# Tail of the edge-group loop: weighing of the last full group moved to GpSimd, and the short final group's work reordered on ScalarE, TensorE and VectorE

A Trainium2 kernel in raw Bass, reviewed for correctness before it was run.

## The reference

~~~python
import numpy as np
import jax
import jax.numpy as jnp
def _softmax(x, axis=-1):
    return jax.nn.softmax(x, axis=axis)
def _gelu(x):
    return jax.nn.gelu(x, approximate=True)
def _silu(x):
    return jax.nn.silu(x)
def _sigmoid(x):
    return jax.nn.sigmoid(x)
def _layernorm(x, axis=-1, eps=1e-05):
    m = jnp.mean(x, axis=axis, keepdims=True)
    v = jnp.var(x, axis=axis, keepdims=True)
    return (x - m) / jnp.sqrt(v + eps)
def _scatter_add(tgt, idx, src, axis=0):
    return tgt.at[idx].add(src)
def _segment_sum(src, seg, n):
    return jax.ops.segment_sum(src, seg, n)
kernel_name = 'mk_gnn_preln_d2_gnn_r32_e14020'
def setup_inputs(seed: int=0):
    np.random.seed(seed)
    _w = jnp.asarray
    def _rec_inputs():
        import jax
        import jax.numpy as jnp
        _gk = jax.random.key(seed)
        x = -0.0003713 + 1 * jax.random.normal(jax.random.fold_in(_gk, 1), (3125, 128), jnp.float32)
        _s = jax.random.randint(jax.random.fold_in(_gk, 2), (25000,), 0, 3125, jnp.int32)
        _d = jax.random.randint(jax.random.fold_in(_gk, 3), (25000,), 0, 3125, jnp.int32)
        _loop = jnp.arange(3125, dtype=jnp.int32)
        src = jnp.concatenate([_s, _d, _loop])
        dst = jnp.concatenate([_d, _s, _loop])
        _o = jnp.argsort(dst, stable=True)
        src = src[_o]
        dst = dst[_o]
        edge_attr_32 = 0.000196303 + 1.00016 * jax.random.normal(jax.random.fold_in(_gk, 11), (53125, 32), jnp.float32)
        return (x, src, dst, edge_attr_32)
    x, src, dst, edge_attr_32 = _rec_inputs()
    def _L0_gnn_setup():
        import jax, jax.numpy as jnp
        import numpy as np
        HEADS = 8
        NEG_SLOPE = 0.2
        N_NODES = 3125
        N_EDGES = 50000
        C_IN = 128
        OUT_CH = 16
        key = jax.random.key(seed)
        k1, k2, k3, k4 = jax.random.split(key, 4)
        x = jax.random.normal(k1, (N_NODES, C_IN), dtype=jnp.float32)
        edge_index = jax.random.randint(k2, (2, N_EDGES), 0, N_NODES, dtype=jnp.int64)
        W = jax.random.normal(k3, (HEADS * OUT_CH, C_IN), dtype=jnp.float32) * 0.05
        att = jax.random.normal(k4, (2 * HEADS * OUT_CH,), dtype=jnp.float32) * 0.1
        bias = jnp.zeros((HEADS * OUT_CH,), dtype=jnp.float32)
        return {'x': x, 'W': W, 'att': att, 'bias': bias, 'edge_index': edge_index}
    _L0_gnn_all = _L0_gnn_setup()
    _L0_gnn_in = {k: v for k, v in _L0_gnn_all.items() if k in ('W', 'att', 'bias')}
    del _L0_gnn_all
    def _L1_gnn_setup():
        import jax, jax.numpy as jnp
        import numpy as np
        import math
        N_NODES = 50000
        N_EDGES = 25000
        D = 128
        H = 8
        HD = D // H
        ED = 32
        key = jax.random.key(seed)
        ks = jax.random.split(key, 16)
        s = 1.0 / math.sqrt(D)
        se = 1.0 / math.sqrt(ED)
        return {'x': jax.random.normal(ks[0], (N_NODES, D), jnp.float32), 'edge_index': jax.random.randint(ks[1], (2, N_EDGES), 0, N_NODES, jnp.int64), 'edge_attr': jax.random.normal(ks[2], (N_EDGES, ED), jnp.float32), 'Wq': jax.random.normal(ks[3], (D, D), jnp.float32) * s, 'bq': jnp.zeros((D,), jnp.float32), 'Wk': jax.random.normal(ks[4], (D, D), jnp.float32) * s, 'bk': jnp.zeros((D,), jnp.float32), 'Wv': jax.random.normal(ks[5], (D, D), jnp.float32) * s, 'bv': jnp.zeros((D,), jnp.float32), 'We': jax.random.normal(ks[6], (ED, H), jnp.float32) * se, 'be': jnp.zeros((H,), jnp.float32), 'Wo': jax.random.normal(ks[7], (D, D), jnp.float32) * s, 'bo': jnp.zeros((D,), jnp.float32), 'gamma': jnp.ones((D,), jnp.float32), 'beta': jnp.zeros((D,), jnp.float32)}
    _L1_gnn_all = _L1_gnn_setup()
    _L1_gnn_in = {k: v for k, v in _L1_gnn_all.items() if k in ('Wq', 'bq', 'Wk', 'bk', 'Wv', 'bv', 'We', 'be', 'Wo', 'bo', 'gamma', 'beta')}
    del _L1_gnn_all
    return {'x': x, 'src': src, 'dst': dst, 'edge_attr_32': edge_attr_32, 'L0_gnn_W': _L0_gnn_in['W'], 'L0_gnn_att': _L0_gnn_in['att'], 'L0_gnn_bias': _L0_gnn_in['bias'], 'L1_gnn_Wq': _L1_gnn_in['Wq'], 'L1_gnn_bq': _L1_gnn_in['bq'], 'L1_gnn_Wk': _L1_gnn_in['Wk'], 'L1_gnn_bk': _L1_gnn_in['bk'], 'L1_gnn_Wv': _L1_gnn_in['Wv'], 'L1_gnn_bv': _L1_gnn_in['bv'], 'L1_gnn_We': _L1_gnn_in['We'], 'L1_gnn_be': _L1_gnn_in['be'], 'L1_gnn_Wo': _L1_gnn_in['Wo'], 'L1_gnn_bo': _L1_gnn_in['bo'], 'L1_gnn_gamma': _L1_gnn_in['gamma'], 'L1_gnn_beta': _L1_gnn_in['beta']}
def reference(x, src, dst, edge_attr_32, L0_gnn_W, L0_gnn_att, L0_gnn_bias, L1_gnn_Wq, L1_gnn_bq, L1_gnn_Wk, L1_gnn_bk, L1_gnn_Wv, L1_gnn_bv, L1_gnn_We, L1_gnn_be, L1_gnn_Wo, L1_gnn_bo, L1_gnn_gamma, L1_gnn_beta):
    import jax
    import jax.numpy as jnp
    def _L0_gnn_ref(x, W, att, bias, edge_index):
        import jax, jax.numpy as jnp
        import numpy as np
        HEADS = 8
        NEG_SLOPE = 0.2
        N_NODES = 3125
        N_EDGES = 50000
        C_IN = 128
        OUT_CH = 16
        N = x.shape[0]
        HF = W.shape[0]
        H, F = (HEADS, HF // HEADS)
        loops = jnp.arange(N, dtype=edge_index.dtype)
        src = jnp.concatenate([edge_index[0], loops])
        dst = jnp.concatenate([edge_index[1], loops])
        h = (x @ W.T).reshape(N, H, F)
        att_src, att_dst = att.reshape(2, H, F)
        a_src = jnp.einsum('nhf,hf->nh', h, att_src)
        a_dst = jnp.einsum('nhf,hf->nh', h, att_dst)
        e = a_src[src] + a_dst[dst]
        e = jnp.where(e >= 0, e, NEG_SLOPE * e)
        m = jax.ops.segment_max(e, dst, num_segments=N)
        p = jnp.exp(e - m[dst])
        denom = jax.ops.segment_sum(p, dst, num_segments=N)
        alpha = p / denom[dst]
        msg = alpha[:, :, None] * h[src]
        out = jax.ops.segment_sum(msg, dst, num_segments=N)
        return out.reshape(N, HF) + bias
    def _L1_gnn_ref(x, edge_index, edge_attr, Wq, bq, Wk, bk, Wv, bv, We, be, Wo, bo, gamma, beta):
        import jax, jax.numpy as jnp
        import numpy as np
        import math
        N_NODES = 50000
        N_EDGES = 25000
        D = 128
        H = 8
        HD = D // H
        ED = 32
        n = x.shape[0]
        residual = x
        q = (x @ Wq + bq).reshape(n, H, HD)
        k = (x @ Wk + bk).reshape(n, H, HD)
        v = (x @ Wv + bv).reshape(n, H, HD)
        src = edge_index[0]
        dst = edge_index[1]
        score = jnp.einsum('ehd,ehd->eh', q[dst], k[src]) / math.sqrt(HD)
        score = score + edge_attr @ We + be
        m = jax.ops.segment_max(score, dst, num_segments=n)
        exp_s = jnp.exp(score - m[dst])
        ssum = jax.ops.segment_sum(exp_s, dst, num_segments=n)
        attn = exp_s / (ssum[dst] + 1e-08)
        msg = attn[..., None] * v[src]
        out = jax.ops.segment_sum(msg, dst, num_segments=n)
        out = out.reshape(n, D) @ Wo + bo
        h = out + residual
        mu = h.mean(-1, keepdims=True)
        var = ((h - mu) ** 2).mean(-1, keepdims=True)
        return (h - mu) / jnp.sqrt(var + 1e-05) * gamma + beta
    edge_index = jnp.stack([src, dst])
    h = jnp.maximum(_layernorm(x, axis=-1), 0.0)
    x = x + _L0_gnn_ref(h, L0_gnn_W, L0_gnn_att, L0_gnn_bias, edge_index)
    h = jnp.maximum(_layernorm(x, axis=-1), 0.0)
    x = x + _L1_gnn_ref(h, edge_index, edge_attr_32, L1_gnn_Wq, L1_gnn_bq, L1_gnn_Wk, L1_gnn_bk, L1_gnn_Wv, L1_gnn_bv, L1_gnn_We, L1_gnn_be, L1_gnn_Wo, L1_gnn_bo, L1_gnn_gamma, L1_gnn_beta)
    return x
_drawn_inputs = setup_inputs
def setup_inputs(seed=0):
    import zlib
    import numpy as np
    out = dict(_drawn_inputs(seed))
    spreads = {'L0_gnn_bias': (0.0, 0.1),
     'L1_gnn_bq': (0.0, 0.8),
     'L1_gnn_bk': (0.0, 0.8),
     'L1_gnn_bv': (0.0, 0.1),
     'L1_gnn_be': (0.0, 0.8),
     'L1_gnn_bo': (0.0, 0.1),
     'L1_gnn_gamma': (1.0, 0.2),
     'L1_gnn_beta': (0.0, 0.1)}
    factors = {'L0_gnn_att': 4.966}
    for name, (base, spread) in spreads.items():
        noise = np.random.default_rng([zlib.crc32(name.encode()), seed]).standard_normal(out[name].shape)
        drawn = base * np.exp(spread * noise) if base else spread * noise
        out[name] = jnp.asarray(drawn.astype(out[name].dtype))
    for name, factor in factors.items():
        out[name] = (out[name] * factor).astype(out[name].dtype)
    return out
~~~

## The kernel before

This version passed the check below.

Parts that the change does not touch are left out, as marked.

~~~python
from contextlib import ExitStack
import concourse.bass as bass
from concourse import mybir
F32 = mybir.dt.float32
BF16 = mybir.dt.bfloat16
I32 = mybir.dt.int32
ALU = mybir.AluOpType
ACT = mybir.ActivationFunctionType
AX = mybir.AxisListType
NODES, EDGES, F, ED, H = 3125, 53125, 128, 32, 8
DH = F // H
P = 128
BN = 125
BLOCKS = NODES // BN
TILES = -(-EDGES // P)
FULL = EDGES // P
REST = EDGES - FULL * P
GV = P // H
GROUPS = -(-(TILES + BLOCKS - 1) // GV)
VISITS = GROUPS * GV
USED = TILES + BLOCKS - 1
LASTQ = -(-(USED - (GROUPS - 1) * GV) // (P // 32))
QUARTERS = 4 * (GROUPS - 1) + LASTQ
SUMMED = QUARTERS * 4
UNROLL = 3
QV = 4
VP = 112
VK = VISITS // VP
GK = VP // GV
SLOT = DH + 2
W0 = F + H
W1 = 2 * F
ROW = 2 * P + 2
ATTR_C = 16
AG = -(-TILES // ATTR_C)
PAD_DST = 4000
BIG = float(2 ** 100)
LOW = -BIG
SLOPE = 0.2
CHUNKS = [(s, min(3, BLOCKS - s)) for s in range(0, BLOCKS, 3)]
PAIRS = -(-BLOCKS // 2)
FOURS = -(-BLOCKS // 4)
NORM_CHUNKS = 3
KV_BEHIND = 3
FAR = 10000.0
X_PARTS = [(0, 1), (1, 3), (3, 6), (6, len(CHUNKS))]
# ... lines 47 to 49 left out
def gnn_kernel(nc, x, src, dst, edge_attr, w0, att, bias0, wq, bq, wk, bk, wv, bv, we, be, wo, bo, gamma,
               beta, out):
    ctx = ExitStack()
    def sb(name, shape, dt=F32):
        return ctx.enter_context(nc.sbuf_tensor(name, shape, dt))
    def sem(name):
        return ctx.enter_context(nc.semaphore(name))
# ... lines 57 to 62 left out
    with ctx:
        edge_rows = nc.dram_tensor("edge_rows", (TILES + 1, ROW), I32, kind="Internal").ap()
        bias_rows = nc.dram_tensor("bias_rows", (TILES + 1, P * H), F32, kind="Internal").ap()
        attr_tail = nc.dram_tensor("attr_tail", (AG * ATTR_C, ED), F32, kind="Internal").ap()
        table0 = nc.dram_tensor("table0", (NODES, W0), F32, kind="Internal").ap()
        table1 = nc.dram_tensor("table1", (NODES, W1), F32, kind="Internal").ap()
# ... lines 69 to 79 left out
        G = sb("G", [P, UNROLL, GV, W1])
# ... lines 81 to 90 left out
        S = sb("S", [P, UNROLL, GV, BN])
        ST_ = sb("ST", [P, GV, P])
        ST = ST_[0:BN, :, :]
        ST_b = ST_[0:BN, :, :].rearrange("p v e -> p (v e)").bitcast(BF16)[:, 0:GV * P].rearrange("p (v e) -> p v e", v=GV)
        PV = sb("PV", [P, GV, H, SLOT])
# ... lines 96 to 134 left out
        FR = sb("FR", [P, 2, P])
        RH = sb("RH", [P, 2, GV])
        D = sb("D", [H, UNROLL, 2, GV + 1])
        CCM = sb("CCM", [P, 2, GV])
        CC = sb("CC", [P, 2])
        FF = sb("FF", [P, P])
        MM = sb("MM", [P, P])
        DD = sb("DD", [P, 2, P])
        EP = sb("EP", [P, 2, P])
        PS = sb("PS", [P, P])
        DF = sb("DF", [H, 2])
        R8 = sb("R8", [H, H])
        OHF = sb("OHF", [H, BN])
        AL = sb("AL", [BN, H])
# ... lines 149 to 162 left out
        FL = sb("FL", [TILES // QV, 2, QV])
# ... lines 164 to 169 left out
        WA = sb("WA", [P, F + 2 * H])
# ... lines 171 to 179 left out
        bank = [ctx.enter_context(nc.psum_tensor(f"bank{i}", [P, 512], F32)) for i in range(8)]
# ... lines 181 to 207 left out
        NODE_SEMS = ("halves", "xc", "std", "inverse", "scales", "hn", "hT_ps", "hT", "feat", "feat_out", "feat_done")
        LOOP_SEMS = dict(S_ready=QUARTERS, distances=QUARTERS, t_done=QUARTERS, st_ready=QUARTERS, expanded=QUARTERS, qk_done=0,
# ... lines 210 to 223 left out
        L = [Layer(0), Layer(1)]
# ... lines 225 to 227 left out
        NODE_SEMS = NODE_SEMS[:6]
        F_ = Layer("f")
# ... lines 230 to 245 left out
        def _(sp):
# ... lines 247 to 272 left out
            for k, b in enumerate((bias0, bq, bk, bv, bo, gamma, beta)):
                sp.dma_start(rowv[:, k, :], b.rearrange("(a f) -> a f", a=1).to_broadcast([BN, F])).then_inc(s_w, 16)
                if k % 2:
                    table_rows(3 + k // 2)
            sp.dma_start(be_r[:, :], be.rearrange("(a f) -> a f", a=1).to_broadcast([P, H])).then_inc(s_w, 16)
            for n in range(6, len(CHUNKS)):
                table_rows(n)
# ... lines 280 to 284 left out
            sp.wait_ge(s_tail, 32)
            sp.wait_ge(s_penfree, -(-GROUPS // 3))
            def step(g, u, i, new, mid, old):
                if not has_attr(g, new):
                    return
                wait(sp, a_T, g - UNROLL + 1)
                to = attr_in[:, u, :]
                for lo, hi in ((0, 112), (112, 127)):
# ... lines 293 to 317 left out
        def _(pool):
# ... lines 319 to 347 left out
            then(pool.affine_select(out=Rep4, in_=Rep4, compare_op=ALU.not_equal, fill=1.0,
                                    base=0, pattern=[[-GV, GK], [-1, GV], [0, H]], channel_multiplier=1))
            for t, w, k in ((headmask, H, DH), (Vsel, GV, H)):
                then(pool.affine_select(out=t[:, :], in_=ones[:, 0:w], compare_op=ALU.is_ge, fill=0.0,
                                        base=0, pattern=[[-k, w]], channel_multiplier=1))
                then(pool.affine_select(out=t[:, :], in_=t[:, :], compare_op=ALU.is_ge, fill=0.0,
                                        base=k - 1, pattern=[[k, w]], channel_multiplier=-1))
            pool.sem_inc(s_const, 1)
            pool.wait_ge(s_er, 160)
            pool.wait_ge(s_tidx, 1)
            for k in range(VK):
                pool.indirect_dma_start(rows_i[:, k, :], None, edge_rows,
                                        bass.IndirectOffsetOnAxis(ap=tidx[:, k:k + 1], axis=0)).then_inc(s_rows, 16)
            pool.memset(acc[:, :, :], 0.0).then_inc(s_acc0, 1)
            def gathers(n, table, w):
                s = L[n]
                for g in range(GROUPS):
                    u = g % UNROLL
                    for j in range(quarters(g)):
                        if n == 1 and g == UNROLL - 1 and j == 0:
                            pool.wait_ge(s_ebt, VK * H)
                        wait(pool, s["pv_ready"], 4 * (g - UNROLL) + j + 1)
                        for v in range(QV * j, QV * j + QV):
                            pool.indirect_dma_start(
                                G[:, u, v, 0:w], None, table,
                                bass.IndirectOffsetOnAxis(ap=idx_all[:, g * GV + v:g * GV + v + 1], axis=0)
                            ).then_inc(s_gath[u][j], 16)
            pool.wait_ge(s_idx0, 1)
            pool.wait_ge(s_tab[0], 16 * len(CHUNKS))
            gathers(0, table0, W0)
            pool.wait_ge(s_ebout, 16)
            pool.wait_ge(s_bz, 16)
            wait(pool, L[0]["pv_ready"], 4 * (GROUPS - 1))
            for k in range(VK):
                pool.indirect_dma_start(bias_v[:, k, :, :].rearrange("p e h -> p (e h)"), None, bias_rows,
                                        bass.IndirectOffsetOnAxis(ap=tidx[:, k:k + 1], axis=0)).then_inc(s_ebin, 16)
            wait(pool, L[1]["halves"], len(CHUNKS))
            pool.memset(acc[:, :, :], 0.0).then_inc(s_acc0, 1)
            pool.wait_ge(s_tab[1], 16 * PAIRS)
            gathers(1, table1, W1)
        @block.scalar
        def _(act):
            act.dma_start(w0n[:, :], w0).then_inc(s_w0, 16)
            for k in range(2):
                act.dma_start(attc[:, k:k + 1], att.rearrange("(t p a) -> t p a", p=P, a=1)[k]).then_inc(s_w0, 16)
            act.dma_start(edge_rows[0:FULL, 0:P], src[0:FULL * P].rearrange("(t c) -> t c", c=P)).then_inc(s_er, 16)
            act.dma_start(edge_rows[1:FULL, P:ROW],
                          bass.AP(tensor=dst.tensor, offset=P - 1, ap=[[P, FULL - 1], [1, P + 2]])).then_inc(s_er, 16)
            act.wait_ge(s_const, 1)
            act.dma_start(edge_rows[0:1, P + 1:ROW], dst[0:P + 1].rearrange("(a c) -> a c", a=1)).then_inc(s_er, 16)
            act.dma_start(edge_rows[FULL:FULL + 1, 0:REST], src[FULL * P:EDGES].rearrange("(a c) -> a c", a=1)).then_inc(s_er, 16)
            act.dma_start(edge_rows[FULL:FULL + 1, P:P + 1 + REST],
# ... lines 400 to 407 left out
            act.wait_ge(s_wps, 2)
            act.activation(WA[:, 0:F], sm[:, 0:F], ACT.Copy).then_inc(s_wc, 1)
            act.activation(WA[:, F:F + 2 * H], sm[:, F:F + 2 * H], ACT.Copy).then_inc(s_wc, 1)
            def spread(s, c):
                wait(act, s["xc"], c + 1)
# ... lines 413 to 420 left out
            def features0(n):
                b0, nb = CHUNKS[n]
                wait(act, L[0]["feat"], n + 1)
                got = ex[n % 2][0:BN, 0:nb * (F + 2 * H)].rearrange("p (b f) -> p b f", b=nb)
                act.activation(h0[:, b0:b0 + nb, :], got[:, :, 0:W0], ACT.Copy).then_inc(L[0].sem["feat_out"], 1)
                act.activation(nd[:, b0:b0 + nb, 0:H], got[:, :, W0:W0 + H], ACT.Copy).then_inc(L[0].sem["feat_done"], 1)
            for k in range(len(CHUNKS) + 3):
                if k < len(CHUNKS):
# ... lines 429 to 433 left out
            act.wait_ge(s_vt, 2)
            act.activation(idx_all[:, 0:VISITS], tp[0][:, 0:VISITS], ACT.Copy).then_inc(s_vte, 1)
            act.activation(lid[:, :], tp[1][:, 0:VISITS], ACT.Copy).then_inc(s_vte, 1)
            act.wait_ge(s_vte, 2)
            act.sem_inc(s_idx0, 1)
            act.wait_ge(s_vt, 3)
            for k, w in enumerate((H * SLOT, F, 3 * 2 * H)):
                act.activation(offs[k], ex[0][0:1, 0:VISITS], ACT.Copy, scale=float(w)).then_inc(s_vte, 1)
            act.wait_ge(s_vt, 4)
            for k in range(2):
                to = chain_pen[:, k, :].rearrange("p (g v) -> p g v", v=GV)
                act.activation(to[:, :, ::-1] if k else to, bank[4 + k][0:H, 0:VISITS].rearrange("p (g v) -> p g v", v=GV),
                               ACT.Copy, scale=BIG).then_inc(s_vte, 1)
            act.wait_ge(s_vt, 5)
            act.activation(first_lid[:, :], sm[0:H, 256:256 + GROUPS], ACT.Copy).then_inc(s_vte, 1)
            for c in range(-(-GROUPS // 3)):
                ng = min(3, GROUPS - 3 * c)
                act.wait_ge(s_pent, c + 1)
                wait(act, s_penfree, c - 1)
                act.activation(prod[:, c % 2, 0:ng * (P + 2)], ms[c % 2][:, 0:ng * (P + 2)], ACT.Copy,
                               scale=BIG).then_inc(s_pene, 1)
            def layer(n):
                s = L[n]
                pen_f = pen[:, :, :].rearrange("p g e -> p (g e)")
                def evac(g, j):
                    wait(act, s["t_done"], 4 * g + j + 1)
                    wait(act, s["expanded"], 4 * (g - 1) + j + 1)
                    act.activation((ST if n else ST_b)[:, QV * j:QV * j + QV, :],
                                   tp[j % 2][0:BN, :].rearrange("p (v e) -> p v e", v=QV), ACT.Copy).then_inc(s.sem["st_ready"], 1)
                def one_hot(g, u, j):
                    wait(act, s["mm_done"], GV * (g - UNROLL + 1))
                    for v in range(QV * j, QV * j + QV):
                        last = act.activation(S[:, u, v, :], iota_n[:, 0:BN], ACT.Abs,
                                              bias=lid[:, bass.ds(g * GV + v, 1)], scale=-1.0)
                    last.then_inc(s.sem["distances"], 1)
                    wait(act, s["distances"], 4 * g + j + 1)
                    act.activation(S[:, u, QV * j:QV * j + QV, :], S[:, u, QV * j:QV * j + QV, :], ACT.Relu,
                                   bias=ones[:, 0:1], scale=-1.0).then_inc(s.sem["S_ready"], 1)
                def step(g, u, i, new, mid, old):
                    q = g - 1
                    k = 2 - n
                    if new:
                        one_hot(g, u, 0)
                    if mid and n == 0:
                        wait(act, s["scoreT"], q + 1)
                        wait(act, s["dd_ready"], 2 * q)
                        act.activation(esT[:, :], sT[:, P:2 * P], ACT.Copy).then_inc(s.sem["esT_ready"], 1)
                    if new:
                        for j in range(new):
                            if j + 1 < new:
                                one_hot(g, u, j + 1)
                            evac(g, j)
                    if mid:
                        wait(act, s["dd_ready"], k * (q + 1))
                        wait(act, s["pT"], q)
                        act.activation(EP[:, 0:k, :], DD[:, 0:k, :], ACT.Exp).then_inc(s.sem["p_ready"], 1)
                    if new:
                        if n == 0:
                            wait(act, s["expanded"], 4 * g + new)
                            wait(act, s["scoreT"], g)
                            wait(act, s["score_parts"], g)
                            act.activation(es[:, :, :, :], ex[0][:, 0:GV * 2 * H].rearrange("p (v k h) -> p k v h", k=2, h=H), ACT.Copy).then_inc(s.sem["es_ready"], 1)
                        if n == 0 and has_attr(g, new):
                            wait(act, a_T, g + 1)
                            wait(act, a_mm, g)
                            act.activation(attrT[:, :], ex[1][:, :], ACT.Copy).then_inc(a_Te, 1)
                    if mid:
                        wait(act, s["al_mm"], q + 1)
                        wait(act, s["rescaled"], q)
                        act.activation(AL[:, :], sm[0:BN, 128:128 + H], ACT.Exp).then_inc(s.sem["al_ready"], 1)
                    if new:
                        wait(act, s["m_done"], g - UNROLL + 1)
                        if n == 0:
                            wait(act, s["ps_ready"], g - UNROLL + 1)
                        act.activation(pcur[:, u, :], pen_f[:, bass.ds(g * (P + 1), P + 1)], ACT.Copy).then_inc(s.sem["pcur_ready"], 1)
                    if mid:
                        wait(act, s["pT"], q + 1)
                        wait(act, s["mm_done"], GV * q)
                        act.activation(PV[:, :, :, DH:DH + k].rearrange("p v h k -> p (v h) k"),
                                       sT[:, 2 * P:(2 + k) * P].rearrange("p (k c) -> p c k", k=k), ACT.Copy).then_inc(s.sem["pcols"], 1)
                    if n == 0 and has_attr(g, new):
                        wait(act, a_mm, g + 1)
                        act.activation(eb_nat[:, bass.ds(g * (ATTR_C * H), ATTR_C * H)], sm[:, 256:256 + ATTR_C * H],
                                       ACT.Copy).then_inc(a_out, 1)
                run_groups(step)
            act.wait_ge(s_penfree, -(-GROUPS // 3))
            layer(0)
            for k in range(len(CHUNKS) + 1):
                if k < len(CHUNKS):
                    spread(L[1], k)
                if k:
                    normalised(L[1], k - 1, hn, xs, ACT.Relu)
                    b0, nb = CHUNKS[k - 1]
                    wait(act, L[1]["hT_ps"], k)
                    act.activation(HT_all[:, b0 * BN:(b0 + nb) * BN], tp[(k - 1) % 2][:, 0:nb * BN], ACT.Copy).then_inc(L[1].sem["hT"], 1)
            for h in range(H):
                act.wait_ge(s_ebt, VK * (h + 1))
# ... lines 531 to 533 left out
            def msgs_transposed(n):
                act.wait_ge(s_fT, n + 1)
                wait(act, s_fo, n - 1)
                nb = CHUNKS[n][1]
                act.activation(HT[:, n % 2, 0:nb * BN], tp[n % 2][:, 0:nb * BN], ACT.Copy).then_inc(s_fTe, 1)
            for k in range(len(CHUNKS) + 3):
                if k < len(CHUNKS):
# ... lines 541 to 546 left out
        def _(pe):
# ... lines 548 to 594 left out
            pe.wait_ge(s_vte, 2)
            pe.matmul(sm[0:H, 256:256 + GROUPS], E0[:, :], lid[:, 0:VISITS:GV], start=True, stop=True).then_inc(s_vt, 1)
            pe.wait_ge(s_const, 3)
            pe.wait_ge(s_vte, 7)
# ... lines 599 to 605 left out
            def layer(n):
# ... lines 607 to 609 left out
                def one_hot_T(g, u, j):
# ... lines 611 to 614 left out
                    last.then_inc(s.sem["t_done"], 1)
                def expand(g, j):
                    wait(pe, s["st_ready"], 4 * g + j + 1)
                    if n:
                        wait(pe, s["qk_done"], 4 * g + j - 1)
                    elif j == 0:
                        wait(pe, s["es_ready"], g)
                    for k in range(QV):
                        v = QV * j + k
# ... lines 624 to 627 left out
                        for part in range(3):
                            last = pe.matmul(ex[0][:, v * 2 * H:(v + 1) * 2 * H], ST_b[:, v, :],
                                             nodes[:, bass.ds(off + part * 2 * H, 2 * H)], start=part == 0, stop=part == 2)
                    last.then_inc(s.sem["expanded"], 1)
                def sums(g, u, p):
                    r, ur = g - 2, (u + 1) % UNROLL
                    if p == 0:
                        wait(pe, s["pcols"], r + 1)
                    if p % 2 == 0:
                        wait(pe, s["pv_ready"], 4 * r + p // 2 + 1)
                    wait(pe, s["acc_added"], GV * r + 2 * p - 2)
                    for k in range(2):
# ... lines 640 to 642 left out
                def step(g, u, i, new, mid, old):
                    q = g - 1
                    if mid:
                        wait(pe, s["scores_ready"], q + 1)
                        wait(pe, s["pcols"], q)
                        wait(pe, s["dd_ready"], (2 - n) * q)
                        if n == 0:
                            wait(pe, s["es_ready"], q + 1)
                            wait(pe, s["esT_ready"], q)
                            pe.transpose(sT[:, P:2 * P], es[:, 1, :, :].rearrange("p v h -> p (v h)"), ident[:, :])
                        pe.transpose(sT[:, 0:P], sc[:, :, :].rearrange("p v h -> p (v h)"), ident[:, :]).then_inc(s.sem["scoreT"], 1)
                    if new:
                        pe.load(regs, offs[1 if n else 2][:, bass.ds(g * GV, GV)])
                        one_hot_T(g, u, 0)
                    if 2 * old > 0:
                        sums(g, u, 0)
                    if mid:
                        wait(pe, s["rh_ready"], q + 1)
                        wait(pe, s["x_done"], q)
                        wait(pe, s["u_done"], q)
                        wait(pe, s["al_ready"], q)
                        if n == 0:
                            wait(pe, a_out, attr_done(q))
                        pe.matmul(sm[0:H, 0:2 * GV], Hsel[:, :], RH[:, :, :].rearrange("p k v -> p (k v)"),
                                  start=True, stop=True).then_inc(s.sem["hop1"], 1)
                    if 2 * old > 1:
                        sums(g, u, 1)
                    if new:
                        one_hot_T(g, u, 1)
                    if mid:
                        wait(pe, s["x_done"], q + 1)
                        wait(pe, s["u_done"], q + 1)
                        wait(pe, s["carry"], q + 1)
                        wait(pe, s["cc_mul"], q)
                        d = D[:, (u + 2) % UNROLL, :, :]
                        for k in range(2):
                            last = pe.matmul(sm[:, 64 + GV * k:64 + GV * k + GV], HselT[:, :, :].rearrange("p v h -> p (v h)"),
                                             d[:, k, k:k + GV], start=True, stop=True)
                        last.then_inc(s.sem["hop2"], 1)
                    if 2 * old > 2:
                        sums(g, u, 2)
                    if new > 2:
                        one_hot_T(g, u, 2)
                    if 2 * old > 3:
                        sums(g, u, 3)
                    if new:
                        expand(g, 0)
                        expand(g, 1)
                    if new > 3:
                        one_hot_T(g, u, 3)
                    if 2 * old > 4:
                        sums(g, u, 4)
                    if new > 2:
                        expand(g, 2)
                    if 2 * old > 5:
                        sums(g, u, 5)
                    if new > 3:
                        expand(g, 3)
                    if 2 * old > 6:
                        sums(g, u, 6)
                    if n == 0 and has_attr(g, new):
                        pe.wait_ge(s_attr[u], 48 * (i + 1))
                        wait(pe, a_Te, g)
                        for k in range(QV):
                            last = pe.transpose(ex[1][:, k * P:k * P + P], attr_in[:, u, k * P:k * P + P], ident[:, :])
                        last.then_inc(a_T, 1)
                    if mid:
# ... lines 710 to 716 left out
                        pe.matmul(sm[0:BN, 128:128 + H], OHF[:, :], R8[:, :], start=True, stop=True).then_inc(s.sem["al_mm"], 1)
                    if 2 * old > 7:
                        sums(g, u, 7)
                    if n == 0 and has_attr(g, new):
                        wait(pe, a_Te, g + 1)
                        wait(pe, a_out, g)
# ... lines 723 to 778 left out
        def _(ve):
# ... lines 780 to 822 left out
            for k in range(2):
                ve.tensor_scalar(attblk[:, k * H:k * H + H], headmask[:, :], attc[:, k:k + 1], None, op0=ALU.mult).then_inc(s_v, 1)
            n_v[0] += 2
            ve.wait_ge(s_v, n_v[0])
# ... lines 827 to 842 left out
            def shifts(s, c):
                wait(ve, s["inverse"], c + 1)
                b0, nb = CHUNKS[c]
                ve.scalar_tensor_tensor(st[:, 1, b0:b0 + nb], mv[:, b0:b0 + nb, 0], -1.0, st[:, 5, b0:b0 + nb],
                                        op0=ALU.mult, op1=ALU.mult).then_inc(s.sem["scales"], 1)
            def transposed0(n):
                wait(ve, L[0]["hT_ps"], n + 1)
# ... lines 850 to 906 left out
            ve.tensor_reduce(Hsel[:, :], ident[:, :].rearrange("p (v h) -> p h v", h=H), AX.X, ALU.add).then_inc(s_v, 1)
            ve.tensor_scalar(Wqkv[:, 0:F], Wqkv[:, 0:F], DH ** -0.5, None, op0=ALU.mult).then_inc(s_v, 1)
            n_v[0] += 2
            then(ve.tensor_scalar(rowv[:, 1, :], rowv[:, 1, :], DH ** -0.5, None, op0=ALU.mult))
            for c in range(-(-GROUPS // 3)):
# ... lines 912 to 914 left out
                ve.tensor_tensor(pen[:, 3 * c:3 * c + ng, :], d[:, :, 0:P + 1], d[:, :, 1:P + 2], ALU.subtract).then_inc(s_penfree, 1)
            ve.wait_ge(s_penfree, -(-GROUPS // 3))
            ve.wait_ge(s_vte, 8)
            ve.wait_ge(s_bz, 16)
            def layer(n):
# ... lines 920 to 922 left out
                def step(g, u, i, new, mid, old):
# ... lines 924 to 930 left out
                    def load_offsets(k):
                        if old:
                            half = regs[k * GV // 2:(k + 1) * GV // 2]
                            ve.load(half, offs[0][:, bass.ds(r * GV + k * (GV // 2), GV // 2)])
                            off.extend(ve.snap(x, min_val=0, max_val=(BLOCKS - 1) * H * SLOT) for x in half)
                    def qk_product(j):
                        if j >= new or n == 0:
                            return
                        ve.wait_ge(s_gath[u][j], gathered(n, u, j, i))
                        wait(ve, s["expanded"], 4 * g + j + 1)
                        wait(ve, s["score_parts"], 4 * g + j - 1)
                        ve.tensor_tensor(prod[:, j % 2, :].rearrange("p (v f) -> p v f", v=QV),
                                         ex[j % 2][:, :].rearrange("p (v f) -> p v f", v=QV),
                                         G[:, u, QV * j:QV * j + QV, 0:F], ALU.mult).then_inc(s.sem["qk_done"], 1)
                    def qk_sum(j):
                        if j >= new or n == 0:
                            return
                        wait(ve, s["qk_done"], 4 * g + j + 1)
                        wait(ve, s["scores_ready"], g)
                        ve.tensor_reduce(raw[:, QV * j:QV * j + QV, :].rearrange("p v h -> p (v h)"),
                                         prod[:, j % 2, :].rearrange("p (c d) -> p c d", d=DH), AX.X,
                                         ALU.add).then_inc(s.sem["score_parts"], 1)
                    def add_rows():
                        if not mid or (isinstance(g, int) and q >= BLOCKS):
                            return
                        for to, row in ((xs, 0),) if n == 0 else ((hn, 4), (xs, 6)):
                            block = to[:, :, :].rearrange("p b f -> p (b f)")[:, bass.ds(q * F, F)]
                            ve.tensor_tensor(block, block, rowv[:, row, :], ALU.add).then_inc(s.sem["rows_added"], 1)
                    def score_sum():
                        if not new or n == 1:
                            return
                        for j in range(new):
                            ve.wait_ge(s_gath[u][j], gathered(n, u, j, i))
                        wait(ve, s["es_ready"], g + 1)
                        wait(ve, s["scores_ready"], g)
                        ve.tensor_tensor(raw[:, :, :], es[:, 0, :, :],
                                         G[:, u, :, F:W0], ALU.add).then_inc(s.sem["score_parts"], 1)
                    def scores():
                        if not new:
                            return
                        wait(ve, s["score_parts"], 4 * g + new if n else g + 1)
                        wait(ve, s["scoreT"], g)
                        if n == 0:
                            ve.scalar_tensor_tensor(sc[:, :, :], raw[:, :, :], SLOPE, raw[:, :, :], op0=ALU.mult,
# ... lines 975 to 979 left out
                    def loop_max():
                        if not mid or n == 1:
                            return
                        wait(ve, s["scoreT"], q + 1)
                        wait(ve, s["esT_ready"], q + 1)
                        wait(ve, s["f_done"], q)
                        ve.tensor_tensor(smax[:, :], sT[:, 0:P], esT[:, :], ALU.max).then_inc(s.sem["smax_ready"], 1)
                    def edge_scans():
# ... lines 988 to 992 left out
                        else:
                            wait(ve, s["scoreT"], q + 1)
                        wait(ve, s["rh_ready"], q)
                        ve.tensor_tensor_scan(FR[:, 0, :], p0, score, LOW, ALU.add, ALU.max).then_inc(s.sem["edge_scans"], 1)
                        ve.tensor_tensor_scan(FR[:, 1, :], p1[:, ::-1], score[:, ::-1], LOW, ALU.add, ALU.max).then_inc(s.sem["edge_scans"], 1)
                    def edge_maxima():
# ... lines 999 to 1002 left out
                        ve.tensor_tensor(RH[:, :, :], Vsel[:, :].unsqueeze(1).to_broadcast([P, 2, GV]),
                                         FR[:, :, P - 1:P].to_broadcast([P, 2, GV]), ALU.mult).then_inc(s.sem["rh_ready"], 1)
                    def visit_scans():
                        if not mid:
# ... lines 1007 to 1019 left out
                    def outer_maxima():
# ... lines 1021 to 1024 left out
                        ve.tensor_tensor(CCM[:, :, :], sm[:, 64:64 + 2 * GV].rearrange("p (k v) -> p k v", k=2),
                                         Vsel[:, :].unsqueeze(1).to_broadcast([P, 2, GV]), ALU.mult).then_inc(s.sem["cc_mul"], 1)
                    def outer_columns():
                        if not mid:
# ... lines 1029 to 1055 left out
                        wait(ve, s["r8_ready"], q)
                        ve.tensor_tensor(DF[:, 0:1], CC[0:H, 0:1], MM[0:H, 0:1], ALU.subtract).then_inc(s.sem["df"], 1)
                        ve.tensor_scalar(OHF[:, :], iota_n[0:H, 0:BN], first_lid[:, bass.ds(q, 1)], None, op0=ALU.is_equal).then_inc(s.sem["ohf_ready"], 1)
                    def shrink():
                        if not mid:
                            return
                        wait(ve, s["df"], 2 * q + 1)
                        ve.tensor_scalar(DF[:, 1:2], DF[:, 0:1], 0.0, -200.0, op0=ALU.min, op1=ALU.max).then_inc(s.sem["df"], 1)
                    def shrink_heads():
                        if not mid:
                            return
                        wait(ve, s["df"], 2 * q + 2)
                        wait(ve, s["al_mm"], q)
                        ve.tensor_scalar(R8[:, :], ident[0:H, 0:H], DF[:, 1:2], None, op0=ALU.mult).then_inc(s.sem["r8_ready"], 1)
                    def loop_weights():
                        if not mid or n == 1:
                            return
                        wait(ve, s["p_ready"], q + 1)
                        wait(ve, s["pT"], q)
                        ve.scalar_tensor_tensor(PS[:, :], p0, 0.0, EP[:, 1, :], op0=ALU.is_lt, op1=ALU.mult).then_inc(s.sem["ps_ready"], 1)
                    def weigh(j):
                        if j >= old:
                            return
                        wait(ve, s["pcols"], r + 1)
                        wait(ve, s["mm_done"], GV * r)
                        c0 = F if n else 0
                        rows = G[:, ur, QV * j:QV * j + QV, c0:c0 + F].rearrange("p v (h d) -> p v h d", h=H)
                        ve.tensor_tensor(PV[:, QV * j:QV * j + QV, :, 0:DH], rows,
                                         PV[:, QV * j:QV * j + QV, :, DH:DH + 1].to_broadcast([P, QV, H, DH]), ALU.mult).then_inc(s.sem["pv_ready"], 1)
                    def rescale():
                        if not old:
                            return
                        wait(ve, s["al_ready"], r + 1)
                        wait(ve, s["acc_added"], GV * r)
                        a = acc_f[:, bass.ds(off[0], H * SLOT)].rearrange("p (h k) -> p h k", h=H)
                        ve.tensor_tensor(a, a, AL[:, :].unsqueeze(2).to_broadcast([BN, H, SLOT]), ALU.mult).then_inc(s.sem["rescaled"], 1)
                    def add(v):
                        if v >= old * QV:
                            return
                        if v == 0:
                            wait(ve, s["rescaled"], r + 1)
                        if v % 2 == 0:
                            wait(ve, s["mm_done"], GV * r + v + 2)
# ... lines 1099 to 1107 left out
                    edge_scans()
                    rescale()
                    edge_maxima()
                    add(0)
                    visit_scans()
                    add(1)
                    carry()
                    add(2)
                    weigh(2)
                    outer_maxima()
                    add(3)
                    outer_columns()
                    add(4)
                    forward_maxima()
                    add(5)
                    node_maxima()
                    add(6)
                    differences()
                    weigh(3)
                    add(7)
                    shrink()
                    qk_product(0)
                    add(8)
                    shrink_heads()
                    qk_sum(0)
                    add(9)
                    qk_product(1)
                    add(10)
                    loop_weights()
                    qk_sum(1)
                    add(11)
                    qk_product(2)
                    add(12)
                    qk_sum(2)
                    add(13)
                    qk_product(3)
                    score_sum()
                    add(14)
                    qk_sum(3)
                    add(15)
                    scores()
                    add_rows()
                run_groups(step)
                wait(ve, s["acc_added"], SUMMED)
            layer(0)
            accs = acc[:, :, :].rearrange("p b (h k) -> p b h k", h=H)
            lsum, pself = accs[:, :, :, DH], accs[:, :, :, DH + 1]
            def flat(t):
                return t.rearrange("p b (h d) -> p b h d", d=DH)
            accm = accs[:, :, :, 0:DH]
            def part_of(k):
                last = CHUNKS[min(k + NORM_CHUNKS, len(CHUNKS)) - 1]
# ... lines 1160 to 1202 left out
            for i in range(FOURS):
                nb = min(4, BLOCKS - 4 * i)
                ve.wait_ge(s_qmm, i + 1)
                ve.tensor_tensor(q_sb[:, 4 * i:4 * i + nb, :], node_bank(i)[0:BN, 0:nb * F].rearrange("p (b f) -> p b f", b=nb),
                                 rowv[:, 1, :].unsqueeze(1).to_broadcast([BN, nb, F]), ALU.add).then_inc(s_q, 1)
            ve.wait_ge(s_q, FOURS)
            then(ve.memset(D[:, :, :, :], LOW))
# ... lines 1210 to 1214 left out
            def messages(c):
# ... lines 1216 to 1221 left out
                ve.tensor_tensor(flat(work2[:, b, :]), accm[:, b, :, :], nst[:, 1, b, :].unsqueeze(3).to_broadcast([BN, nb, H, DH]),
                                 ALU.mult).then_inc(s_fin_on, 1)
            def outcome(c):
                b0, nb = CHUNKS[c]
                b = slice(b0, b0 + nb)
                wait(ve, F_["hn"], c + 1)
                ve.tensor_tensor(work[:, b, :], work[:, b, :], rowv[:, 5, :].unsqueeze(1).to_broadcast([BN, nb, F]),
                                 ALU.mult).then_inc(s_gain, 1)
                ve.wait_ge(s_gain, c + 1)
                ve.tensor_tensor(work[:, b, :], work[:, b, :], xs[:, b, :], ALU.add).then_inc(s_res, 1)
# ... lines 1232 to 1249 left out
_INS = ['x', 'src', 'dst', 'edge_attr_32', 'L0_gnn_W', 'L0_gnn_att', 'L0_gnn_bias', 'L1_gnn_Wq', 'L1_gnn_bq',
        'L1_gnn_Wk', 'L1_gnn_bk', 'L1_gnn_Wv', 'L1_gnn_bv', 'L1_gnn_We', 'L1_gnn_be', 'L1_gnn_Wo', 'L1_gnn_bo',
        'L1_gnn_gamma', 'L1_gnn_beta']
_OUTS = [((3125, 128), 'float32')]
def kernel(**inputs):
# ... lines 1255 to 1260 left out
    for name in _INS:
        a = _np.ascontiguousarray(inputs[name])
        arrays[f"in_{name}_dram"] = a
        args.append(nc.dram_tensor(f"in_{name}_dram", a.shape, _mybir.dt.from_np(a.dtype), kind="ExternalInput").ap())
    for i, (shape, dtype) in enumerate(_OUTS):
        dt = _mybir.dt.from_np(_np.dtype(dtype))
        args.append(nc.dram_tensor(f"out_{i}_dram", shape, dt, kind="ExternalOutput").ap())
# ... lines 1268 to 1272 left out
~~~

## The change

The change shortens the drain of the grouped edge loop. VectorE no longer multiplies the gathered rows by their softmax weights for group `GROUPS - 2`. GpSimd, idle once its gathers are issued, does those four quarter products and signals `pv_ready` in VectorE's place. For the short final group (`new == LASTQ`), TensorE expands earlier, ScalarE copies the loop parts before the exponentials, and VectorE finishes the scores before the remaining accumulator additions, so that the last softmax chain starts sooner.

~~~diff
--- before.py
+++ after.py
@@ -371,11 +371,23 @@
                             pool.indirect_dma_start(
                                 G[:, u, v, 0:w], None, table,
                                 bass.IndirectOffsetOnAxis(ap=idx_all[:, g * GV + v:g * GV + v + 1], axis=0)
                             ).then_inc(s_gath[u][j], 16)
+            def weigh_last_full_group(n):
+                s = L[n]
+                r = GROUPS - 2
+                u = r % UNROLL
+                c0 = F if n else 0
+                wait(pool, s["pcols"], r + 1)
+                for j in range(GV // QV):
+                    rows = G[:, u, QV * j:QV * j + QV, c0:c0 + F].rearrange("p v (h d) -> p v h d", h=H)
+                    pool.tensor_tensor(PV[:, QV * j:QV * j + QV, :, 0:DH], rows,
+                                       PV[:, QV * j:QV * j + QV, :, DH:DH + 1].to_broadcast([P, QV, H, DH]),
+                                       ALU.mult).then_inc(s.sem["pv_ready"], 1)
             pool.wait_ge(s_idx0, 1)
             pool.wait_ge(s_tab[0], 16 * len(CHUNKS))
             gathers(0, table0, W0)
+            weigh_last_full_group(0)
             pool.wait_ge(s_ebout, 16)
             pool.wait_ge(s_bz, 16)
             wait(pool, L[0]["pv_ready"], 4 * (GROUPS - 1))
             for k in range(VK):
@@ -482,18 +494,22 @@
                         for j in range(new):
                             if j + 1 < new:
                                 one_hot(g, u, j + 1)
                             evac(g, j)
+                    def loop_parts():
+                        wait(act, s["expanded"], 4 * g + new)
+                        wait(act, s["scoreT"], g)
+                        wait(act, s["score_parts"], g)
+                        act.activation(es[:, :, :, :], ex[0][:, 0:GV * 2 * H].rearrange("p (v k h) -> p k v h", k=2, h=H), ACT.Copy).then_inc(s.sem["es_ready"], 1)
+                    if n == 0 and new == LASTQ:
+                        loop_parts()
                     if mid:
                         wait(act, s["dd_ready"], k * (q + 1))
                         wait(act, s["pT"], q)
                         act.activation(EP[:, 0:k, :], DD[:, 0:k, :], ACT.Exp).then_inc(s.sem["p_ready"], 1)
                     if new:
-                        if n == 0:
-                            wait(act, s["expanded"], 4 * g + new)
-                            wait(act, s["scoreT"], g)
-                            wait(act, s["score_parts"], g)
-                            act.activation(es[:, :, :, :], ex[0][:, 0:GV * 2 * H].rearrange("p (v k h) -> p k v h", k=2, h=H), ACT.Copy).then_inc(s.sem["es_ready"], 1)
+                        if n == 0 and new > LASTQ:
+                            loop_parts()
                         if n == 0 and has_attr(g, new):
                             wait(act, a_T, g + 1)
                             wait(act, a_mm, g)
                             act.activation(attrT[:, :], ex[1][:, :], ACT.Copy).then_inc(a_Te, 1)
@@ -678,15 +694,19 @@
                         for k in range(2):
                             last = pe.matmul(sm[:, 64 + GV * k:64 + GV * k + GV], HselT[:, :, :].rearrange("p v h -> p (v h)"),
                                              d[:, k, k:k + GV], start=True, stop=True)
                         last.then_inc(s.sem["hop2"], 1)
+                    if new == LASTQ:
+                        expand(g, 0)
                     if 2 * old > 2:
                         sums(g, u, 2)
                     if new > 2:
                         one_hot_T(g, u, 2)
+                    if new == LASTQ:
+                        expand(g, 1)
                     if 2 * old > 3:
                         sums(g, u, 3)
-                    if new:
+                    if new > 2:
                         expand(g, 0)
                         expand(g, 1)
                     if new > 3:
                         one_hot_T(g, u, 3)
@@ -1073,9 +1093,9 @@
                         wait(ve, s["p_ready"], q + 1)
                         wait(ve, s["pT"], q)
                         ve.scalar_tensor_tensor(PS[:, :], p0, 0.0, EP[:, 1, :], op0=ALU.is_lt, op1=ALU.mult).then_inc(s.sem["ps_ready"], 1)
                     def weigh(j):
-                        if j >= old:
+                        if j >= old or r == GROUPS - 2:
                             return
                         wait(ve, s["pcols"], r + 1)
                         wait(ve, s["mm_done"], GV * r)
                         c0 = F if n else 0
@@ -1125,8 +1145,21 @@
                     differences()
                     weigh(3)
                     add(7)
                     shrink()
+                    if new == LASTQ:
+                        qk_product(0)
+                        shrink_heads()
+                        qk_product(1)
+                        loop_weights()
+                        qk_sum(0)
+                        score_sum()
+                        qk_sum(1)
+                        scores()
+                        for v in range(8, GV):
+                            add(v)
+                        add_rows()
+                        return
                     qk_product(0)
                     add(8)
                     shrink_heads()
                     qk_sum(0)
~~~

## The check

The check is the build for the chip, then a run in the instruction-level simulator with its race detector on. The run must end, and the outputs must be finite and agree with the reference within bounds. The ways it can end:

A. it passes
B. a data race: two accesses to the same memory (SBUF, PSUM or DRAM) that nothing orders, a PSUM bank conflict among them
C. a semaphore race: a wait that different increments can meet, or an increment or clear that is not ordered with a wait and can change what the wait sees
D. deadlock or hang: instructions wait on each other for ever, whether the build finds the cycle, the simulator stops, or the run times out
E. NaN or inf turns up in an output or on the way
F. wrong values: finite, but they differ from the reference by more than the check allows
G. a read of memory that was never written or still holds another tile's data, or an access out of bounds
H. the build refuses the kernel: no space, an operand or instruction that the hardware rules do not allow, or a check of the builder such as low-precision accumulation
I. the chip stops the program with an error

## The review, before the run

Sizes: TILES = 416, USED = 440, GROUPS = 28, LASTQ = 2, QUARTERS = 110. The affected groups are r = 26 (`GROUPS - 2`, slot u = 2) and g = 27, which has two quarters.

**`pv_ready`, counts per layer (least trusted).** VectorE used to give 110 increments per layer. `if j >= old or r == GROUPS - 2: return` has no condition on `n`, so it drops the four of r = 26 in both layers. The replacement is `weigh_last_full_group(n)`.

- Layer 0: the call `weigh_last_full_group(0)` follows `gathers(0, table0, W0)`. The total is 104 + 4 + 2 = 110.
- Layer 1: GpSimd's program ends with `gathers(1, table1, W1)`, and no call with 1 follows. The first hunk grows by 12 lines, 11 for the definition and one for the call, and the next hunk is shifted by exactly 12. Nothing was therefore added after the second gathers.

In layer 1, VectorE reaches 104 increments after r = 25. At g = 28 TensorE enters `sums(g, u, 0)` and waits `4 * r + p // 2 + 1` = 105 on `pv_ready`.

Nothing can supply that increment. VectorE's next ones belong to r = 27, at g = 29. At g = 28 VectorE itself stops at `add(0)`, which waits `mm_done` ≥ 16·26 + 2 = 418 from those same sums. ScalarE stops at `pcols` for q = 27, which waits `mm_done` ≥ 432. GpSimd has finished its program. All three wait for ever. The hang page of the Trainium skill names such unsatisfiable waits as a usual cause.

**`r == GROUPS - 2` with a loop value.** `add_rows` guards its comparison with `isinstance(g, int)`, so g is probably a runtime value in part of the loop. If `==` there gives a truthy object, every looped `weigh` vanishes and layer 0 already stalls. If it raises, the build stops. If it is False, the layer 1 stall stands.

**Two engines incrementing `pv_ready` in layer 0: ordered.**
- GpSimd waits `pcols` ≥ 27. ScalarE gives that after `mm_done` ≥ 416, which TensorE reaches only after `pv_ready` 104.
- VectorE's r = 27 increments wait `mm_done` ≥ 432, which needs 108.
- Each wait can be met by one increment only.

**PV.** The same chain orders GpSimd's write after TensorE's reads of group 25, and after ScalarE's weight columns.

**G slot 2.**
- The gathers reach GpSimd's read through VectorE's `s_gath` waits, the score chain and `pcols`.
- No later layer 0 gather uses slot 2.
- The `bias_v` loads still follow the `pv_ready` wait of 108.

**GpSimd operands.** All three are fp32 in SBUF with the shapes VectorE used. PSUM is not touched.

**Short group g = 27, layer 0.**
- `expand(g, 0)` needs `st_ready` 109 and `es_ready` 27, and ScalarE supplies both without needing a later sum.
- `loop_parts()` needs `expanded` 110, `scoreT` 27 and `score_parts` 27. All come before `sums(3)` or from the step before.
- `sums(5)` needs `acc_added` 408, which `add(7)` gives before the new branch.
- `sums(6)` needs 410, after `scores()`. None of the branch's waits up to `add(9)`, which gives the 410 (`p_ready` 27, `es_ready` 28 and `al_mm` 26 among them), depends on `sums(6)`, so there is no cycle.

**Short group, layer 1.** `qk_product(0)` and `qk_product(1)` use two different slices of `prod`. Their `expanded` waits are 109 and 110, and their `score_parts` waits are 107 and 108. Quarters 2 and 3 do not exist there, so the early `return` loses nothing: adds 8 to 15, `scores()` and `add_rows()` are all in the branch.

**`es` and `ex[0]`.** Reuse is still guarded by `scoreT`, `score_parts` and `es_ready`.

**Numerics.** The product is the same fp32 multiplication on another engine.

Chances: A 2%, B 2%, C 2%, D 89%, E 0.5%, F 1%, G 0.5%, H 3%, I 0%.
Forecast: D.

## The result

The version deadlocked.

~~~text
DeadlockException: Deadlock detected!
simulate(): machine quiescent with 5 timeline(s) still parked — deadlock:
  core 0 I-231: parked on SemWait { wait: SyncWait { sync_type: semaphore, id: 145, ant_name: Some("result"), wait_mode: sem_ge_imm, wait_value: Some(1), wait_reg: None }, receive_overhead_ns: 0 }
  core 0 I-24116: parked on SemWait { wait: SyncWait { sync_type: semaphore, id: 174, ant_name: Some("pv_ready"), wait_mode: sem_ge_imm, wait_value: Some(215), wait_reg: None }, receive_overhead_ns: 12 }
  core 0 I-36664: parked on SemWait { wait: SyncWait { sync_type: semaphore, id: 175, ant_name: Some("mm_done"), wait_mode: sem_ge_imm, wait_value: Some(858), wait_reg: None }, receive_overhead_ns: 11 }
  core 0 I-37087: parked on SemWait { wait: SyncWait { sync_type: semaphore, id: 96, ant_name: Some("barrier_Pool_Activation_PE_DVE_SP_gather"), wait_mode: sem_ge_imm, wait_value: Some(4), wait_reg: None }, receive_overhead_ns: 8 }
  core 0 I-6516: parked on SemWait { wait: SyncWait { sync_type: semaphore, id: 169, ant_name: Some("dd_ready"), wait_mode: sem_ge_imm, wait_value: Some(84), wait_reg: None }, receive_overhead_ns: 4 }
  Core 0: DVE waits for PE, PE waits for DVE.
  Core 0: DVE is stuck at I-36664 (EventSemaphore, just before kernel.py:1122): mm_done (Sem175) is 856 and must be >= 858. PE I-24117 (Matmult, kernel.py:656) would add 1, but comes 1 instruction after I-24116, where PE is stuck; 23 more instructions would add to it.
  Core 0: PE is stuck at I-24116 (EventSemaphore, just before kernel.py:656): pv_ready (Sem174) is 214 and must be >= 215. DVE I-36815 (TensorTensor, kernel.py:1103) would add 1, but comes 62 instructions after I-36664, where DVE is stuck; 1 more instruction would add to it.
  Core 0: SP is stuck at I-231 (DMACopy, kernel.py:310): result (Sem145) is 0 and must be >= 1. DVE I-36948 (TensorTensor, kernel.py:1264) would add 1, but comes 123 instructions after I-36664, where DVE is stuck; 8 more instructions would add to it.
  Core 0: ACT is stuck at I-6516 (EventSemaphore, just before kernel.py:508): dd_ready (Sem169) is 83 and must be >= 84. DVE I-36728 (TensorTensor, kernel.py:1074) would add 1, but comes 30 instructions after I-36664, where DVE is stuck.
  Core 0: PL is stuck at I-37087 (EventSemaphore, just after kernel.py:371): barrier_Pool_Activation_PE_DVE_SP_gather (Sem96) is 0 and must be >= 4. ACT I-37078 (Drain, just after kernel.py:431) would add 1, but comes 58 instructions after I-6516, where ACT is stuck; 3 more instructions would add to it.
~~~

## The repair

A later version passed the same check. Against the failing version:

~~~diff
--- before.py
+++ after.py
@@ -391,18 +391,19 @@
             pool.wait_ge(s_bz, 16)
             wait(pool, L[0]["pv_ready"], 4 * (GROUPS - 1))
             for k in range(VK):
                 pool.indirect_dma_start(bias_v[:, k, :, :].rearrange("p e h -> p (e h)"), None, bias_rows,
                                         bass.IndirectOffsetOnAxis(ap=tidx[:, k:k + 1], axis=0)).then_inc(s_ebin, 16)
             wait(pool, L[1]["halves"], len(CHUNKS))
             pool.memset(acc[:, :, :], 0.0).then_inc(s_acc0, 1)
             pool.wait_ge(s_tab[1], 16 * PAIRS)
             gathers(1, table1, W1)
+            weigh_last_full_group(1)
         @block.scalar
         def _(act):
             act.dma_start(w0n[:, :], w0).then_inc(s_w0, 16)
             for k in range(2):
                 act.dma_start(attc[:, k:k + 1], att.rearrange("(t p a) -> t p a", p=P, a=1)[k]).then_inc(s_w0, 16)
             act.dma_start(edge_rows[0:FULL, 0:P], src[0:FULL * P].rearrange("(t c) -> t c", c=P)).then_inc(s_er, 16)
             act.dma_start(edge_rows[1:FULL, P:ROW],
                           bass.AP(tensor=dst.tensor, offset=P - 1, ap=[[P, FULL - 1], [1, P + 2]])).then_inc(s_er, 16)
             act.wait_ge(s_const, 1)
~~~

## Why

**The fault.** The guard `if j >= old or r == GROUPS - 2:` takes the weighing of group 26 away from VectorE in both layers, because `weigh` belongs to both and the guard does not test `n`. GpSimd's replacement, `weigh_last_full_group(n)`, is called once, as `weigh_last_full_group(0)`. After `gathers(1, table1, W1)` GpSimd's program ends. In layer 1 nobody weighs group 26 and nobody gives its four `pv_ready` increments.

**The arithmetic.** GROUPS is 28 and QUARTERS is 110, so layer 0 gives 104 + 4 + 2 = 110 increments. The printed numbers fit layer 1 counting on from layer 0's totals, although the lines that set those offsets are left out.

- `pv_ready`: 110 + 104 = 214, the value found. `sums` for r = 26 waits `4 * r + p // 2 + 1` = 105, so 215.
- `mm_done`: 440 + 416 = 856, the value found. `add(0)` for r = 26 waits 418, so 858.
- `dd_ready`: two per group in layer 0 give 56, and 27 more give 83. ScalarE waits `k * (q + 1)` with q = 27, so 84.

**Order in the code, step g = 28 of layer 1.**
- VectorE skips `weigh` for r = 26 and reaches `add(0)`. `differences()` stands after `add(6)`, and the `weigh` calls for r = 27 belong to step 29.
- TensorE reaches `sums(g, u, 0)`, where the `pv_ready` wait stands before the matmuls that raise `mm_done`.
- ScalarE's first wait in this step is on `dd_ready`, ahead of the exponential.

TensorE waits for `pv_ready` 215. VectorE's only remaining increments come later than its own `add(0)`. VectorE waits there for `mm_done`, which only TensorE's sums behind its wait can raise. ScalarE waits for VectorE's `differences()`. SP waits for the final result. GpSimd has issued its last gather and sits in the closing barrier, "just after kernel.py:371".

The tool sees a cycle between VectorE and TensorE, but the cause is a missing producer. It lists one VectorE instruction and "1 more instruction" that would add to `pv_ready`. Those two are the quarters of r = 27, and 214 + 2 = 216 falls short of the layer's 220. For `mm_done` it lists 24 outstanding, 16 for r = 26 and 8 for r = 27, which would reach 880.

**The repair.** The one added line, `weigh_last_full_group(1)`, is the whole cure. GpSimd waits for `pcols` of group 26, which ScalarE gives in step 27 without needing anything from step 28. It then multiplies the rows in slot 2 of `G` and raises `pv_ready` to 218. VectorE's last two make 220.

The line supplies the missing work as well as the missing count. Had the wait merely been relaxed, TensorE would have summed whatever `PV` still held from group 25 (not run). The wait was right.

**What has nothing to do with it.** The earlier `expand` calls, `loop_parts()` and VectorE's early `return` for the short group are unchanged in the passing version. The failing run had already gone through them in layer 0, and, except for `loop_parts()`, which runs in layer 0 alone, in layer 1's step 27, before it stopped.

**What stays open.** The loop driver and the semaphore offsets are not printed. The run does show that `r == GROUPS - 2` did not drop the other groups, since `pv_ready` reached exactly 214.

## On a chip

It would hang a chip too: the increments are missing from the instruction streams, so TensorE's wait can never be met and the run would end in a timeout (not run). This rests on the code's counts and on the Trainium skill's page "Debugging Trainium Hangs", which names unsatisfiable semaphore waits among the causes of kernel hangs.

## The review in hindsight

The review named the cause and the letter. The deciding step was to count `pv_ready` per layer: the guard removes four increments in both layers, while the only call is `weigh_last_full_group(0)`. It also checked that no call could hide after the second gathers, by noting that the first hunk adds 12 lines and the next hunk is shifted by exactly 12. Its 105 and 418 are the printed 215 and 858 less layer 0's totals.

There is one real slip. It says "ScalarE stops at `pcols` for q = 27, which waits `mm_done` ≥ 432". In ScalarE's step the wait on `dd_ready` stands earlier, and `differences()`, which feeds it, stands after VectorE's blocked `add(0)`. ScalarE therefore parks at `dd_ready`, as the tool reports. The order of the waits in the printed step could be read before any run, though the line that raises `dd_ready` is left out and its place had to be inferred. The outcome is the same.

The doubt over `r == GROUPS - 2` with a loop value was fairly left open, since the loop driver is not printed. The count of 214 closes it.

## What to carry to other kernels

When work and its semaphore increments move from one engine to another, count the increments again for every layer or pass that runs the shared code, not only the first. A guard that removes the old producer everywhere needs a new producer at every place it fires. When the tool reports a cycle, add the increments it still lists to the present value: if the sum falls short of the highest value that a wait of the phase needs, look for a missing producer, because reordering the waits alone cannot meet that wait.
